# A change to a kernel

A Trainium2 kernel in raw Bass. Each change is traced through the code before it is run; then its result is given, and at the end why.

## The inputs

The reference program's inputs, by name, type and shape:

~~~text
x: float32 [1, 48, 128, 128]
L0_conv_qkv_w: float32 [144, 48]
L0_conv_dw_w: float32 [144, 1, 3, 3]
L0_conv_proj_w: float32 [48, 48]
L0_conv_temperature: float32 [1, 1, 1]
L1_conv_w_in: float32 [288, 48]
L1_conv_w_dw: float32 [288, 1, 3, 3]
L1_conv_fft_mask: float32 [288, 1, 1, 8, 5]
L1_conv_w_out: float32 [48, 144]
L2_conv_A_log: float32 [192, 192]
L2_conv_D_param: float32 [192]
L2_conv_W_B: float32 [192, 192]
L2_conv_b_B: float32 [192]
L2_conv_W_C: float32 [192, 192]
L2_conv_b_C: float32 [192]
L2_conv_W_dt: float32 [192, 192]
L2_conv_b_dt: float32 [192]
L3_conv_w1_off: float32 [48, 48, 3, 3]
L3_conv_b1_off: float32 [48]
L3_conv_w2_off: float32 [4, 48, 1, 1]
L3_conv_b2_off: float32 [4]
L3_conv_w1_mod: float32 [48, 48, 3, 3]
L3_conv_b1_mod: float32 [48]
L3_conv_w2_mod: float32 [48, 48, 1, 1]
L3_conv_b2_mod: float32 [48]
~~~

## The kernel

This version passes the check below. Parts that the changes do not touch are left out, as marked.

~~~python
import numpy as np
from contextlib import ExitStack
import concourse.bass as bass
from concourse import mybir
F32 = mybir.dt.float32
BF16 = mybir.dt.bfloat16
F16 = mybir.dt.float16
I32 = mybir.dt.int32
U32 = mybir.dt.uint32
ALU = mybir.AluOpType
ACT = mybir.ActivationFunctionType
AX = mybir.AxisListType
ds = bass.ds
C = 48
H = W = 128
NPIX = H * W
LO = slice(0, C)
HI = slice(64, 64 + C)
# ... lines 19 to 21 left out
BLK = 512
P = 128
# ... lines 24 to 26 left out
    def sb(self, name, shape, dt=F32):
        return self.ctx.enter_context(self.nc.sbuf_tensor(f"{self.tag}_{name}", shape, dt))
    def ps(self, name, shape, dt=F32):
        return self.ctx.enter_context(self.nc.psum_tensor(f"{self.tag}_{name}", shape, dt))
    def sem(self, name):
        return self.nc.alloc_semaphore(f"{self.tag}_{name}")
# ... lines 33 to 35 left out
        loaded, cleared = n.sem("loaded"), n.sem("cleared")
        block = ctx.enter_context(nc.Block())
        @block.sync
        def _(sp):
            for k in range(4):
                rows = slice(k * NPIX // 4, (k + 1) * NPIX // 4)
                sp.dma_start(image[HI, W + rows.start:W + rows.stop], x[:, rows]).then_inc(loaded, 16)
            sp.wait_ge(loaded, 64)
        @block.vector
        def _(dve):
            nc.vector.memset(image[:, 0:W], 0.0).then_inc(cleared, 1)
            nc.vector.memset(image[:, (1 + H) * W:ROWS * W], 0.0).then_inc(cleared, 1)
            nc.vector.memset(image[0:64, W:(1 + H) * W], 0.0).then_inc(cleared, 1)
            dve.wait_ge(cleared, 3)
# ... lines 50 to 72 left out
        block = ctx.enter_context(nc.Block())
# ... lines 74 to 112 left out
        def _(pe):
            pe.wait_ge(aggregated, u + 1)
            nc.tensor.matmul(avg[:, 0:1], gmean[HI, :], mv[HI, 0:1], start=True, stop=True).then_inc(group_mean, 1)
            pe.wait_ge(moments, u + 1)
            nc.tensor.matmul(avg[:, 1:2], gmean[HI, :], dev[HI, 1:2], start=True, stop=True).then_inc(group_var, 1)
        @block.scalar
        def _(act):
            act.wait_ge(step, steps + 3)
            nc.scalar.activation(sd, var, ACT.Sqrt).then_inc(root, 1)
            if write_normalised:
                act.wait_ge(step, steps + 9)
                for px in quarters[2:]:
                    nc.scalar.activation(image[LO, px], image[HI, px], ACT.Identity, bias=shift,
                                         scale=rstd).then_inc(normalised, 1)
def wait_past(eng, sem, value):
    if not isinstance(value, int) or value > 0:
        eng.wait_ge(sem, value)
# ... lines 130 to 135 left out
        rows = x_split[0:SPAN, ds((row0 + dy) * W, 4 * W)].rearrange("c (r w) -> c r w", w=W)
        o0, o1 = max(0, -dx), W - max(0, dx)
        for half in range(2):
# ... lines 139 to 144 left out
V_ONE = C
QB = 1024
KT = 128
NQB, NKT = NPIX // QB, NPIX // KT
# ... lines 149 to 154 left out
        ln = Names(nc, layer, "a")
# ... lines 156 to 177 left out
        scale = n.sb("scale", [P, 2 * C + 8])
# ... lines 179 to 182 left out
        unit = n.sb("unit", [SPAN, BLK])
# ... lines 184 to 191 left out
        loaded, prepared, cleared, made, v_sum, x_high, x_low = (n.sem(s) for s in (
            "loaded", "prepared", "cleared", "made", "v_sum", "x_high", "x_low"))
        weights_ready = n.sem("weights_ready")
        qk_conv, v_conv, squared, norms, rooted, inverse, unit_ready, hi_ready, lo_ready = (n.sem(s) for s in (
            "qk_conv", "v_conv", "squared", "norms", "rooted", "inverse", "unit_ready", "hi_ready", "lo_ready"))
# ... lines 197 to 199 left out
        block = ctx.enter_context(nc.Block())
# ... lines 201 to 219 left out
        def _(pool):
            nc.gpsimd.memset(x_split[32:64, :], 0.0).then_inc(cleared, 1)
            pool.wait_ge(cleared, 1)
            nc.gpsimd.memset(out_w[:, :], 0.0).then_inc(cleared, 1)
            nc.gpsimd.memset(k_pair[:, :], 0.0).then_inc(cleared, 1)
            nc.gpsimd.memset(values[:, :, :], 0.0).then_inc(cleared, 1)
            pool.wait_ge(cleared, 4)
            nc.gpsimd.memset(values[:, :, V_ONE:V_ONE + 1], 1.0).then_inc(cleared, 1)
# ... lines 228 to 404 left out
        block = ctx.enter_context(nc.Block())
# ... lines 406 to 441 left out
        def _(sp):
            def load(qb, slot):
                px = ds(qb * QB, QB)
                for dst, half in ((q_pair[LO], 0), (q_pair[HI], 1), (q_swap[LO], 1), (q_swap[HI], 0)):
                    sp.dma_start(dst[:, slot, :], q_halves[half, :, px]).then_inc(q_loaded[slot], 16)
            sp.wait_ge(q_cleared, 2)
            load(0, 0)
            load(1, 1)
            with sp.Fori(1, NQB // 2) as pair:
                for slot in range(2):
                    sp.wait_ge(scores_ready, (pair * 2 + slot - 1) * NKT)
                    load(pair * 2 + slot, slot)
# ... lines 454 to 616 left out
PATCH = 8
# ... lines 618 to 621 left out
SLAB = PATCH + 2
WP = W + 2
def patch_filter_layer(nc, image, gmean, norm, sems, ident, d):
    group_norm(nc, "gn1", image, gmean, norm, sems, False)
    with ExitStack() as ctx:
# ... lines 627 to 655 left out
        loaded, cleared, made = n.sem("loaded"), n.sem("cleared"), n.sem("made")
        staged, turned, turned_copied, spectrum, spectrum_copied, mixed, masked, inverted, placed, halo = (
            n.sem(s) for s in ("staged", "turned", "turned_copied", "spectrum", "spectrum_copied", "mixed", "masked",
                               "inverted", "placed", "halo"))
# ... lines 660 to 678 left out
            def _(pool):
                for t in (slab_a, slab_b, slab_c):
                    nc.gpsimd.memset(t[:, :, :, :], 0.0).then_inc(cleared, 1)
                nc.gpsimd.memset(gate_c[:, :, :], 0.0).then_inc(cleared, 1)
                nc.gpsimd.memset(w_oc[:, :], 0.0).then_inc(cleared, 1)
                nc.gpsimd.memset(acc_c[:, :, :], 0.0).then_inc(cleared, 1)
                nc.gpsimd.memset(dwc[:, :], 0.0).then_inc(cleared, 1)
                nc.gpsimd.memset(w_in[:, :], 0.0).then_inc(cleared, 1)
                nc.gpsimd.memset(spec[:, :, :], 0.0).then_inc(cleared, 1)
        with nc.Block() as block:
            @block.vector
            def _(dve):
                nc.vector.tensor_tensor(mask[:, :], mask[:, :], mask2[:, :], ALU.add).then_inc(made, 1)
                dve.wait_ge(made, 1)
                nc.vector.tensor_scalar(mask[:, :], mask[:, :], 0.5, None, ALU.mult).then_inc(made, 1)
                for t in range(9):
                    nc.vector.tensor_scalar(diag[:, t, :], ident[:, :], dwa[:, t:t + 1], None,
                                            ALU.mult).then_inc(made, 1)
                dve.wait_ge(made, 11)
        block = ctx.enter_context(nc.Block())
# ... lines 699 to 820 left out
        def _(dve):
# ... lines 822 to 856 left out
            def stage(r, hf):
# ... lines 858 to 860 left out
                dst = staged_x.rearrange("c (p y x) -> c p y x", y=PATCH, x=PATCH)
# ... lines 862 to 913 left out
def last_taps(nc, dve, k, sem, acc, slab, w):
    for t in range(9):
        src = slab[:, 0, t // 3, t % 3:t % 3 + W]
# ... lines 917 to 919 left out
        else:
            dve.wait_ge(sem, k * 9 + t)
            ins = nc.vector.scalar_tensor_tensor(out=acc[:, 0, :], in0=src, scalar=w[0:m, t:t + 1], in1=acc[:, 0, :],
                                                 op0=ALU.mult, op1=ALU.add)
        ins.then_inc(sem, 1)
WIN = 2
D = C * WIN * WIN
D1 = D - P
# ... lines 928 to 952 stand in the diff
        w_dt = n.sb("w_dt", [SPAN, 4, D])
        w_u = n.sb("w_u", [SPAN, 4, D])
        bias_bc = n.sb("bias_bc", [P, 4])
# ... lines 956 to 962 left out
        both = n.sb("both", [HALF_D, 2, BLK])
        rest = n.sb("rest", [HALF_D, 2, BLK])
        part = n.sb("part", [HALF_D, 3, 2, BLK], BF16)
        ps_b = n.ps("ps_b", [P, 4, BLK])
        ps_dt = n.ps("ps_dt", [HALF_D, 2, BLK])
# ... lines 968 to 976 stand in the diff
        def _(sp):
            sp.wait_ge(cleared, 3)
            for dst, src in ((w_bc[LO, :, :, :], d["w_bc"]), (w_dt[LO, :, :], d["w_dt"]), (w_u[LO, :, :], d["w_pick"]),
# ... lines 980 to 985 stand in the diff
                    sp.nop(nofuse=True)
                    sp.dma_start(skip_rows[half * HALF_D:(half + 1) * HALF_D, ds(i * BLK, BLK)],
                                 skip[:, :]).then_inc(stored, 16)
                    for k in range(3):
                        sp.wait_ge(split, i * 10 + half * 5 + (1, 3, 5)[k])
                        sp.nop(nofuse=True)
# ... lines 992 to 1001 stand in the diff
                def project(out, w):
                    for place in range(4):
                        rows = image[0:SPAN, ds(i * (16 * W) + W, 16 * W)].rearrange(
                            "c (y a x b) -> c a b y x", a=WIN, b=WIN, x=NT)[:, place // 2, place % 2]
                        last = nc.tensor.matmul(out.rearrange("m (y x) -> m y x", x=NT), w(place), rows,
                                                start=place == 0, stop=place == 3)
                    return last
                for half in range(2):
# ... lines 1010 to 1013 left out
                    project(ps_dt[:, half, :], lambda place: w_dt[:, place, f]).then_inc(dt_ready, 1)
                    if not first:
                        pe.wait_ge(delta_u, (i - 1) * 2 + half + 1)
                        pe.wait_ge(skipped, (i - 1) * 2 + half + 1)
                    pe.nop(nofuse=True)
# ... lines 1019 to 1025 stand in the diff
            tokens(0, True)
            with pe.Fori(1, nblk) as i:
                tokens(i, False)
        @block.scalar
        def _(act):
            def softplus_terms(src, bias, count):
                wait_past(act, exponential, count)
                nc.scalar.activation(sp_abs[:, :], src, ACT.Abs, bias=bias).then_inc(absolute, 1)
# ... lines 1034 to 1038 left out
                nc.scalar.activation(sp_ln[:, :], sp_exp[:, :], ACT.Ln, bias=1.0).then_inc(logarithm, 1)
                nc.scalar.activation(sp_pos[:, :], src, ACT.Relu, bias=bias).then_inc(positive, 1)
            def tokens(i):
                for half in range(2):
                    count = i * 4 + half * 2
                    bias = bias_dt[:, half:half + 1]
                    act.wait_ge(dt_ready, i * 2 + half + 1)
                    softplus_terms(ps_dt[:, half, :], bias, count)
                    act.wait_ge(softplus, count + 1)
                    softplus_terms(both[:, 0, :], bias, count + 1)
# ... lines 1049 to 1056 stand in the diff
                tokens(i)
        @block.vector
        def _(dve):
            def tokens(i):
                for half in range(2):
# ... lines 1062 to 1080 left out
                    nc.vector.tensor_tensor(rest[:, :, :], both[:, :, :], part[:, 0, :, :],
                                            ALU.subtract).then_inc(split, 1)
                    dve.wait_ge(split, nsplit + 2)
                    nc.vector.tensor_copy(part[:, 1, :, :], rest[:, :, :]).then_inc(split, 1)
                    dve.wait_ge(split, nsplit + 3)
                    nc.vector.tensor_tensor(rest[:, :, :], rest[:, :, :], part[:, 1, :, :],
                                            ALU.subtract).then_inc(split, 1)
                    dve.wait_ge(split, nsplit + 4)
                    nc.vector.tensor_copy(part[:, 2, :, :], rest[:, :, :]).then_inc(split, 1)
# ... lines 1090 to 1136 stand in the diff
        block = ctx.enter_context(nc.Block())
# ... lines 1138 to 1266 stand in the diff
        y_in = n.sb("y_in", [P, 2, per, D])
# ... lines 1268 to 1277 stand in the diff
                if g >= 2:
                    sp.wait_ge(turn_ready, (g - 1) * per)
                k = slice(g * per, (g + 1) * per)
                sp.dma_start(y_in[:, g % 2, :, :], y_v[:, k, :]).then_inc(loaded[g % 2], 16)
                sp.dma_start(skip[:, g % 2, :, :], skip_v[:, k, :]).then_inc(loaded[g % 2], 16)
        @block.vector
        def _(dve):
            def group_sum(g):
                dve.wait_ge(loaded[g % 2], 32 * (g // 2 + 1))
                nc.vector.scalar_tensor_tensor(out=y_in[:, g % 2, :, :].rearrange("p k f -> p (k f)"),
                                               in0=y_in[:, g % 2, :, :].rearrange("p k f -> p (k f)"),
                                               scalar=SIGMOID_1,
                                               in1=skip[:, g % 2, :, :].rearrange("p k f -> p (k f)"),
                                               op0=ALU.mult, op1=ALU.add).then_inc(summed, 1)
            for g in range(ngroup):
# ... lines 1293 to 1298 stand in the diff
                            "c (y a x b) -> c a y x b", a=WIN, b=WIN, x=NT)[:, a]
                        src = turned[:, k % 4, 2 * a:2 * a + 2, :].rearrange("c b (y x) -> c y x b", x=NT)
                        nc.vector.tensor_tensor(px, src, px, ALU.add).then_inc(added, 1)
            dve.wait_ge(added, 2 * ntile)
        @block.tensor
        def _(pe):
            for k in range(ntile):
# ... lines 1306 to 1310 left out
                for place in range(4):
                    src = y_in[:, g % 2, k % per, :].rearrange("p (c q) -> p q c", q=4)[:, place]
                    last = nc.tensor.transpose(turned[:, k % 4, place, :], src, ident[:, :])
                last.then_inc(turn_ready, 1)
HEADS = 4 + C
# ... lines 1316 to 1319 left out
def box_layer(nc, image, gmean, norm, sems, ident, d, out):
    group_norm(nc, "gn3", image, gmean, norm, sems, True)
    cells = nc.dram_tensor("cells", [NPIX, CELL], F32, kind="Internal").ap()
    with ExitStack() as layer:
        ln = Names(nc, layer, "b")
# ... lines 1325 to 1327 left out
        with ExitStack() as sums:
            columns = Names(nc, sums, "b").sb("columns", [P, C, H])
# ... lines 1330 to 1332 left out
def convolve_heads(nc, image, ident, d, heads, columns):
    with ExitStack() as ctx:
# ... lines 1335 to 1343 left out
        b1 = n.sb("b1", [SPAN, 1])
# ... lines 1345 to 1354 left out
        cleared, loaded, convolved, activated, headed, biased, staged, turned, columned, x_high, x_low, made, summed, weights_ready = (
            n.sem(s) for s in names)
        block = ctx.enter_context(nc.Block())
# ... lines 1358 to 1360 left out
        def _(sp):
            sp.wait_ge(cleared, 4)
            for dst, src in ((w1[:, :, LO], d["w1_off"]), (w1[:, :, HI], d["w1_mod"]), (b1[LO, :], d["b1_off"]),
                             (b1[HI, :], d["b1_mod"]), (w2[LO, 0:4], d["w2_off"]), (w2[HI, 4:HEADS], d["w2_mod"]),
                             (b2[:, 0:4], d["b2_off"].partition_broadcast(P)),
                             (b2[:, 4:HEADS], d["b2_mod"].partition_broadcast(P))):
                sp.dma_start(dst, src).then_inc(loaded, 16)
        @block.gpsimd
        def _(pool):
            nc.gpsimd.memset(x_split[32:64, :], 0.0).then_inc(cleared, 1)
            pool.wait_ge(cleared, 1)
            for t in (w1[:, :, :], b1[:, :], w2[:, :]):
                nc.gpsimd.memset(t, 0.0).then_inc(cleared, 1)
# ... lines 1374 to 1476 left out
        ps = n.ps("ps", [P, 4, BLK])
        set_up, loaded, down_ready, product, copied, stored = (
            n.sem(s) for s in ("set_up", "loaded", "down_ready", "product", "copied", "stored"))
        block = ctx.enter_context(nc.Block())
# ... lines 1481 to 1496 left out
        def _(dve):
            nc.vector.memset(ones[:, :], 1.0).then_inc(set_up, 1)
            dve.wait_ge(set_up, 1)
            for c in range(C):
                nc.vector.tensor_tensor_scan(out=down[:, :, c], data0=ones[:, :], data1=columns[:, c, :], initial=0.0,
                                             op0=ALU.mult, op1=ALU.add).then_inc(down_ready, 1)
            dve.wait_ge(centre_loaded, 16)
            boxes(nc, dve, ctx, centre, heads, weight, index)
        @block.tensor
        def _(pe):
            pe.wait_ge(loaded, 16)
            pe.wait_ge(down_ready, C)
            for b in range(nblk):
                if b >= 4:
                    pe.wait_ge(copied, b - 3)
                nc.tensor.matmul(ps[:, b % 4, :], tri[:, :],
                                 down[:, :, :].rearrange("p y c -> p (y c)")[:, b * BLK:(b + 1) * BLK],
                                 start=True, stop=True).then_inc(product, 1)
        @block.scalar
        def _(act):
            for b in range(nblk):
                act.wait_ge(product, b + 1)
                nc.scalar.copy(whole[:, b * BLK:(b + 1) * BLK], ps[:, b % 4, :]).then_inc(copied, 1)
# ... lines 1520 to 1528 left out
    part = n.sb("part", [P, H, 2, 2, 2])
# ... lines 1530 to 1546 left out
    then(stt(out=ends(edge, 0), in0=dev[:, 0, :, :], scalar=-MIN_OFFSET, in1=dev[:, 1, :, :],
             op0=ALU.min, op1=ALU.min))
    then(stt(out=ends(edge, 1), in0=dev[:, 0, :, :], scalar=MIN_OFFSET, in1=dev[:, 1, :, :],
             op0=ALU.max, op1=ALU.max))
    then(tt(size[:, :, :], ends(edge, 1), ends(edge, 0), ALU.subtract))
    then(stt(out=area[:, :], in0=size[:, :, 1], scalar=AREA, in1=size[:, :, 0], op0=ALU.mult, op1=ALU.mult))
# ... lines 1553 to 1580 left out
def gather_boxes(nc, image, ident, heads, weight, index, cells, out):
    with ExitStack() as ctx:
# ... lines 1583 to 1587 left out
        total = n.sb("total", [P, C])
        mean = n.sb("mean", [P, slots, C])
        ps = n.ps("ps", [C, 2, BLK])
        gathered = [n.sem(f"gathered{s}") for s in range(slots)]
        chosen, weighed, reduced, divided, turned, added, stored = (n.sem(s) for s in (
            "chosen", "weighed", "reduced", "divided", "turned", "added", "stored"))
        block = ctx.enter_context(nc.Block())
# ... lines 1595 to 1613 left out
        def _(dve):
# ... lines 1615 to 1630 left out
            def add(i, g):
                dve.wait_ge(turned, i * 2 + g + 1)
                px = ds(i * (slots * W) + g * BLK + W, BLK)
# ... lines 1634 to 1648 left out
        def _(pe):
            def rows(i, first=False):
                for g in range(2):
# ... lines 1652 to 1655 left out
                    for j in range(4):
                        last = nc.tensor.transpose(ps[:, g, j * P:(j + 1) * P], mean[:, g * 4 + j, :], ident[:, :])
# ... lines 1658 to 1662 left out
        def _(sp):
            with sp.Fori(0, niter) as i:
                for g in range(2):
                    sp.wait_ge(added, i * 2 + g + 1)
                    sp.nop(nofuse=True)
                    sp.dma_start(out[:, ds(i * (slots * W) + g * BLK, BLK)],
                                 image[HI, ds(i * (slots * W) + g * BLK + W, BLK)]).then_inc(stored, 16)
            sp.wait_ge(stored, 2 * niter * 16)
def real_fourier(m=PATCH):
    half = m // 2
# ... lines 1673 to 1676 left out
    rows, freqs = [], []
# ... lines 1678 to 1684 left out
    return np.array(rows), freqs
def constants():
    basis, _ = real_fourier()
    two = np.zeros((P, P))
    two[0:64, 0:64] = two[64:P, 64:P] = basis
# ... lines 1690 to 1704 stand in the diff
            pick[c, place, c, place] = 1
    pick = pick.reshape(C, 4, D)
    return {
        "gmean": group,
# ... lines 1709 to 1715 stand in the diff
        "fourier_fwd": np.ascontiguousarray(two.T).astype(np.float32),
    }
def mix_order(a, axis):
    a = np.moveaxis(a, axis, -1)
    out = np.zeros(a.shape[:-1] + (MIX,), a.dtype)
# ... lines 1721 to 1725 left out
def host_layout(i):
    f = np.ascontiguousarray
    _, freqs = real_fourier()
    fm = i["L1_conv_fft_mask"].reshape(2 * HID, PATCH, PATCH // 2 + 1)
    mirror = [(-ky % PATCH if kx in (0, PATCH // 2) else ky, kx) for ky, kx in freqs]
    def by_place(w):
        return w.T.reshape(C, 4, -1)
# ... lines 1733 to 1741 stand in the diff
    return {
        "w1_off": conv(i["L3_conv_w1_off"]),
        "w1_mod": conv(i["L3_conv_w1_mod"]),
        "b1_off": f(i["L3_conv_b1_off"].reshape(C, 1)),
        "b1_mod": f(i["L3_conv_b1_mod"].reshape(C, 1)),
# ... lines 1747 to 1767 left out
def program(nc, d, out):
    with ExitStack() as ctx:
        n = Names(nc, ctx, "k")
        image = n.sb("image", [P, ROWS * W])
        norm = n.sb("norm", [P, 2])
        gmean = n.sb("gmean", [SPAN, SPAN])
        ident = n.sb("ident", [P, P])
        loaded = n.sem("loaded")
        with nc.Block() as block:
            @block.sync
            def _(sp):
                sp.dma_start(gmean[:, :], d["gmean"]).then_inc(loaded, 16)
                sp.dma_start(ident[:, :], d["ident"]).then_inc(loaded, 16)
                sp.wait_ge(loaded, 32)
# ... lines 1782 to 1798 left out
~~~

## The check

Each version is built for the chip and then run in the instruction-level simulator with its race detector on. The run must end, and the outputs must be finite and agree with the reference within bounds. A version can fail by a data race, a semaphore race, a deadlock, NaN or inf, wrong values, a read of memory that it has not written, or a refusal by the build. The simulator fills memory that was never written with NaN and refuses most reads of bytes that still belong to an earlier tile. The race detector takes semaphore waits and drains, with what follows from them, as order. Queue order serves between TensorE's matmuls and transposes, except in the row-tile case below; on another engine it does not order a compute instruction's write after an earlier compute instruction's read, whatever the distance. It also counts as data races, when nothing orders them, two engines on one PSUM bank and 32-partition quadrant, reads included; two matmuls from different row tiles of one tiling mode into one bank and quadrant; and two Pool instructions in which different Q7 cores both read or both write the same 16 partitions, the cores being counted from each operand's start partition. A wait on an engine's compute instruction covers its earlier compute instructions. Most reads of SBUF or PSUM bytes last written under another tensor's name are refused, padding included.

## Change 1, to the kernel above

~~~diff
--- before.py
+++ after.py
@@ -928,25 +928,31 @@
 NT = H // WIN
 L = NT * NT
 HALF_D = D // 2
-NPAIR = D // 2
+GD = 6
+NG = D // GD
 CH = 1024
 NCH = L // CH
-QTR = CH // 4
-STEPS = 3 * NCH
-LAG = 3
+SLOTS = GD + GD // 2
+STEPS = SLOTS * NCH
+TB = 32
+UNIT = GD * TB
+UNITS_Y = CH // P
+ROWS_G = GD * 2 * 3
+HALF_K = P // 2
 SIGMOID_1 = float(1.0 / (1.0 + np.exp(-1.0)))
 def scan_layer(nc, image, gmean, norm, sems, ident, d):
     group_norm(nc, "gn2", image, gmean, norm, sems, True)
     parts = nc.dram_tensor("parts", [D, 2, 3, L], BF16, kind="Internal").ap()
     y_rows = nc.dram_tensor("y_rows", [D, L], F32, kind="Internal").ap()
     skip_rows = nc.dram_tensor("skip_rows", [D, L], F32, kind="Internal").ap()
+    kept_image = nc.dram_tensor("kept_image", [C, NPIX], F32, kind="Internal").ap()
     with ExitStack() as layer:
         ln = Names(nc, layer, "s")
-        b_c = [ln.sb(name, [P, L]) for name in ("b0", "b1", "c0", "c1")]
-        project_tokens(nc, image, d, b_c, parts, skip_rows)
-        scan(nc, d, b_c, parts, y_rows)
-    add_scan(nc, image, ident, y_rows, skip_rows)
-def project_tokens(nc, image, d, b_c, parts, skip_rows):
+        b_c = [ln.sb(name, [P, L]) for name in ("b0", "b1", "c0", "c_even", "c_odd")]
+        project_tokens(nc, image, d, b_c, parts, skip_rows, kept_image)
+        scan(nc, image, d, b_c, parts, y_rows)
+    add_scan(nc, image, ident, y_rows, skip_rows, kept_image)
+def project_tokens(nc, image, d, b_c, parts, skip_rows, kept_image):
     with ExitStack() as ctx:
         n = Names(nc, ctx, "t")
         w_bc = n.sb("w_bc", [SPAN, 4, 4, P])
@@ -968,9 +974,9 @@
         ps_u = n.ps("ps_u", [HALF_D, 2, BLK])
         names = ("loaded", "bc_ready", "bc_copied", "dt_ready", "u_ready", "absolute", "exponential", "logarithm",
                  "positive", "softplus", "delta_u", "split", "stored",
-                 "skipped", "cleared")
+                 "skipped", "cleared", "kept")
         (loaded, bc_ready, bc_copied, dt_ready, u_ready, absolute, exponential, logarithm, positive, softplus,
-         delta_u, split, stored, skipped, cleared) = (n.sem(s) for s in names)
+         delta_u, split, stored, skipped, cleared, kept) = (n.sem(s) for s in names)
         block = ctx.enter_context(nc.Block())
         nblk = L // BLK
         @block.sync
@@ -980,6 +986,9 @@
                              (bias_bc[:, :], d["b_bc"]), (bias_dt[:, :], d["b_dt"]),
                              (skip_w[:, :], d["skip"])):
                 sp.dma_start(dst, src).then_inc(loaded, 16)
+            for k in range(4):
+                rows = slice(k * NPIX // 4, (k + 1) * NPIX // 4)
+                sp.dma_start(kept_image[:, rows], image[HI, W + rows.start:W + rows.stop]).then_inc(kept, 16)
             with sp.Fori(0, nblk) as i:
                 for half in range(2):
                     sp.wait_ge(skipped, i * 2 + half + 1)
@@ -992,10 +1001,15 @@
                         dst = parts[half * HALF_D:(half + 1) * HALF_D, :, k, ds(i * BLK, BLK)]
                         sp.dma_start(dst, part[:, k, :, :]).then_inc(stored, 16)
             sp.wait_ge(stored, 16 * 8 * nblk)
+            sp.wait_ge(kept, 64)
         @block.gpsimd
         def _(pool):
             for t in (w_bc[:, :, :, :], w_dt[:, :, :], w_u[:, :, :]):
                 nc.gpsimd.memset(t, 0.0).then_inc(cleared, 1)
+            for k, t in enumerate((b_c[3][HALF_K:P, :], b_c[4][0:HALF_K, :])):
+                pool.wait_ge(cleared, 3 + k)
+                nc.gpsimd.memset(t, 0.0).then_inc(cleared, 1)
+            pool.wait_ge(cleared, 5)
         @block.tensor
         def _(pe):
             def tokens(i, first):
@@ -1019,7 +1033,7 @@
                     project(ps_u[:, half, :], lambda place: w_u[:, place, f]).then_inc(u_ready, 1)
                 for k in range(4):
                     if not first:
-                        pe.wait_ge(bc_copied, (i - 1) * 4 + k + 1)
+                        pe.wait_ge(bc_copied, (i - 1) * 5 + (1, 2, 3, 5)[k])
                     pe.nop(nofuse=True)
                     project(ps_b[:, k, :], lambda place: w_bc[:, place, k, :]).then_inc(bc_ready, 1)
             pe.wait_ge(loaded, 96)
@@ -1049,8 +1063,13 @@
                 for k in range(4):
                     act.wait_ge(bc_ready, i * 4 + k + 1)
                     act.nop(nofuse=True)
-                    nc.scalar.activation(b_c[k][:, ds(i * BLK, BLK)], ps_b[:, k, :], ACT.Identity,
-                                         bias=bias_bc[:, k:k + 1]).then_inc(bc_copied, 1)
+                    if k < 3:
+                        nc.scalar.activation(b_c[k][:, ds(i * BLK, BLK)], ps_b[:, k, :], ACT.Identity,
+                                             bias=bias_bc[:, k:k + 1]).then_inc(bc_copied, 1)
+                    else:
+                        for to, part_k in ((3, slice(0, HALF_K)), (4, slice(HALF_K, P))):
+                            nc.scalar.activation(b_c[to][part_k, ds(i * BLK, BLK)], ps_b[part_k, k, :], ACT.Identity,
+                                                 bias=bias_bc[part_k, k:k + 1]).then_inc(bc_copied, 1)
             act.wait_ge(loaded, 96)
             tokens(0)
             with act.Fori(1, nblk) as i:
@@ -1090,47 +1109,53 @@
             tokens(0)
             with dve.Fori(1, nblk) as i:
                 tokens(i)
-def scan(nc, d, b_c, parts, y_rows):
+def scan(nc, image, d, b_c, parts, y_rows):
     with ExitStack() as ctx:
         n = Names(nc, ctx, "h")
-        decay = n.sb("decay", [P, NPAIR * 3])
-        spread = n.sb("spread", [P, 2, 3, P], BF16)
-        spread_f = n.sb("spread_f", [12, 2, 3, P])
-        gather = n.sb("gather", [P, 3, 2])
+        decay = n.sb("decay", [P, NG * SLOTS])
+        spread = n.sb("spread", [P, 2, SLOTS, P], BF16)
+        diagonal = n.sb("diagonal", [P, TB])
+        pick = n.sb("pick", [P, 4])
         rows = n.sb("rows", [P, 2, CH], BF16)
-        drive = n.sb("drive", [P, 3, CH])
-        state = n.sb("state", [P, 3, 2, CH])
-        read = n.sb("read", [P, 3, CH])
-        y_sb = n.sb("y_sb", [P, 2, QTR])
+        state_odd = n.sb("state_odd", [P, SLOTS, CH])
+        y_sb = n.sb("y_sb", [P, 2, UNIT])
+        room = [image[:, W + k * CH:W + (k + 1) * CH] for k in range(NPIX // CH)]
+        state_even = image[:, W:W + SLOTS * CH].rearrange("p (s t) -> p s t", t=CH)
+        state = [state_even, state_odd[:, :, :]]
+        drive, du_sb = room[SLOTS:SLOTS + 3], room[SLOTS + 3:SLOTS + 6]
+        masked = [room[SLOTS + 6][:, k * 2 * UNIT:(k + 1) * 2 * UNIT] for k in range(2)]
+        spread_f = state_odd[0:ROWS_G, 0:2 * SLOTS * P // CH + 1, :].rearrange("p s t -> p (s t)")[:, 0:2 * SLOTS * P]
         keep = n.ps("keep", [P, 2, CH])
         du = n.ps("du", [P, CH])
-        y = n.ps("y", [P, QTR])
+        y = n.ps("y", [P, BLK])
+        picked = n.ps("picked", [P, BLK])
         loaded, decayed, negated = n.sem("loaded"), n.sem("decayed"), n.sem("negated")
         y_stored = [n.sem("y_stored0"), n.sem("y_stored1")]
         rows_loaded = [n.sem("rows_loaded0"), n.sem("rows_loaded1")]
-        names = ("delta_ready", "du_ready", "keep_ready", "drive_ready", "state_ready", "read_ready", "summed",
-                 "y_copied")
-        (delta_ready, du_ready, keep_ready, drive_ready, state_ready, read_ready, summed,
+        names = ("delta_ready", "du_ready", "du_copied", "keep_ready", "drive_ready", "state_ready", "unit_ready",
+                 "extracted", "selected", "y_copied")
+        (delta_ready, du_ready, du_copied, keep_ready, drive_ready, state_ready, unit_ready, extracted, selected,
          y_copied) = (n.sem(s) for s in names)
         with nc.Block() as block:
             @block.sync
             def _(sp):
-                for dst, src in ((decay[:, :], d["a_log"]), (spread_f[:, :, :, :], d["spread"]),
-                                 (gather[:, :, :], d["gather"])):
+                for dst, src in ((decay[:, :], d["a_log"]), (spread_f, d["spread"]), (diagonal[:, :], d["diagonal"]),
+                                 (pick[:, :], d["pick"])):
                     sp.dma_start(dst, src).then_inc(loaded, 16)
-                sp.wait_ge(loaded, 48)
+                sp.wait_ge(loaded, 64)
             @block.scalar
             def _(act):
-                act.wait_ge(loaded, 48)
+                act.wait_ge(loaded, 64)
                 nc.scalar.activation(decay[:, :], decay[:, :], ACT.Exp).then_inc(decayed, 1)
             @block.vector
             def _(dve):
-                dve.wait_ge(loaded, 48)
+                dve.wait_ge(loaded, 64)
                 nc.vector.memset(spread[:, :, :, :], 0.0).then_inc(negated, 1)
                 nc.vector.memset(rows[:, :, :], 0.0).then_inc(negated, 1)
-                nc.vector.memset(y[:, :], 0.0).then_inc(negated, 1)
+                nc.vector.memset(picked[:, :], 0.0).then_inc(negated, 1)
                 dve.wait_ge(negated, 3)
-                nc.vector.tensor_copy(spread[0:12, :, :, :], spread_f[:, :, :, :]).then_inc(negated, 1)
+                nc.vector.tensor_copy(spread[0:ROWS_G, :, :, :].rearrange("p a s m -> p (a s m)"),
+                                      spread_f).then_inc(negated, 1)
                 dve.wait_ge(decayed, 1)
                 nc.vector.tensor_scalar(decay[:, :], decay[:, :], -1.0, None, ALU.mult).then_inc(negated, 1)
                 dve.wait_ge(negated, 5)
@@ -1138,129 +1163,202 @@
         halves = [slice(h * BLK, (h + 1) * BLK) for h in range(CH // BLK)]
         @block.sync
         def _(sp):
-            def load(pair, c):
-                wait_past(sp, delta_ready, pair * STEPS + 3 * (c - 1))
-                src = parts[ds(pair * 2, 2), :, :, c * CH:(c + 1) * CH].rearrange("f a p l -> (f a p) l")
-                sp.dma_start(rows[0:12, c % 2, :], src).then_inc(rows_loaded[c % 2], 16)
-            def store(pair, c):
-                sp.wait_ge(y_copied, pair * NCH + c + 1)
+            def load(g, c):
+                wait_past(sp, delta_ready, g * STEPS + SLOTS * (c - 1))
+                wait_past(sp, du_ready, g * STEPS + SLOTS * (c - 1))
+                sp.nop(nofuse=True)
+                src = parts[ds(g * GD, GD), :, :, c * CH:(c + 1) * CH].rearrange("f a p l -> (f a p) l")
+                sp.dma_start(rows[0:ROWS_G, c % 2, :], src).then_inc(rows_loaded[c % 2], 16)
+            def store(g, c, half):
+                sp.wait_ge(y_copied, (g * NCH + c) * 2 + half + 1)
+                sp.nop(nofuse=True)
                 for q in range(4):
-                    t0 = c * CH + q * QTR
-                    sp.dma_start(y_rows[ds(pair * 2, 2), t0:t0 + QTR],
-                                 y_sb[32 * q:32 * q + 2, c % 2, :]).then_inc(y_stored[c % 2], 16)
-            def pair_chunks(pair, first=False):
+                    t0 = c * CH + half * BLK + q * P
+                    dst = y_rows[ds(g * GD, GD), t0:t0 + P].rearrange("f (b t) -> b f t", t=TB)
+                    sp.dma_start(dst, y_sb[32 * q:32 * q + 4, half, :].rearrange(
+                        "b (f t) -> b f t", t=TB)).then_inc(y_stored[half], 16)
+            def group(g, first=False):
                 for c in range(NCH):
-                    load(pair, c)
+                    if not (first and c < 2):
+                        load(g, c)
                     if c >= 2:
-                        store(pair, c - 2)
+                        for half in range(2):
+                            store(g, c - 2, half)
                     elif not first:
-                        store(pair - 1, NCH + c - 2)
-            pair_chunks(0, first=True)
-            with sp.Fori(1, NPAIR) as pair:
-                pair_chunks(pair)
+                        for half in range(2):
+                            store(g - 1, NCH + c - 2, half)
+            load(0, 0)
+            load(0, 1)
+            group(0, first=True)
+            with sp.Fori(1, NG) as g:
+                group(g)
             for c in range(NCH - 2, NCH):
-                store(NPAIR - 1, c)
+                for half in range(2):
+                    store(NG - 1, c, half)
             for stored in y_stored:
-                sp.wait_ge(stored, NPAIR * NCH // 2 * 64)
+                sp.wait_ge(stored, NG * NCH * 64)
         @block.tensor
         def _(pe):
-            def broadcast(pair, k):
-                s, c, tile = pair * STEPS + k, k // 3, k % 3
-                if tile == 0:
-                    pe.wait_ge(rows_loaded[c % 2], (pair * (NCH // 2) + c // 2 + 1) * 16)
-                wait_past(pe, drive_ready, s)
+            def delta(g, k):
+                s, c, slot = g * STEPS + k, k // SLOTS % NCH, k % SLOTS
+                if slot == 0:
+                    pe.wait_ge(rows_loaded[c % 2], (g * (NCH // 2) + k // SLOTS // 2 + 1) * 16)
+                wait_past(pe, state_ready, s - 1)
+                pe.nop(nofuse=True)
                 for cols in halves:
-                    last = nc.tensor.matmul(du[:, cols], spread[:, 1, tile, :], rows[:, c % 2, cols],
+                    last = nc.tensor.matmul(keep[:, k % 2, cols], spread[:, 0, slot, :], rows[:, c % 2, cols],
+                                            start=True, stop=True)
+                last.then_inc(delta_ready, 1)
+            def delta_u(g, k):
+                s, c, slot = g * STEPS + k, k // SLOTS % NCH, k % SLOTS
+                if slot == 0:
+                    pe.wait_ge(rows_loaded[c % 2], (g * (NCH // 2) + k // SLOTS // 2 + 1) * 16)
+                wait_past(pe, du_copied, s)
+                pe.nop(nofuse=True)
+                for cols in halves:
+                    last = nc.tensor.matmul(du[:, cols], spread[:, 1, slot, :], rows[:, c % 2, cols],
                                             start=True, stop=True)
                 last.then_inc(du_ready, 1)
-                wait_past(pe, state_ready, s - 1)
-                for cols in halves:
-                    last = nc.tensor.matmul(keep[:, k % 2, cols], spread[:, 0, tile, :], rows[:, c % 2, cols],
-                                            start=True, stop=True)
-                last.then_inc(delta_ready, 1)
-            def total(pair, k):
-                s, tile = pair * STEPS + k, k % 3
-                if tile == 0:
-                    wait_past(pe, y_copied, pair * NCH + k // 3)
-                pe.wait_ge(read_ready, s + 1)
-                for q in range(4):
-                    last = nc.tensor.matmul(y[32 * q:32 * q + 2, :], gather[:, tile, :],
-                                            read[:, k % 3, q * QTR:(q + 1) * QTR], start=tile == 0, stop=tile == 2)
-                last.then_inc(summed, 1)
-            def pair_steps(pair, first=False):
+            def unit(g, c, q):
+                h = state[c % 2]
+                w = (g * NCH + c) * UNITS_Y + q
+                if q == 0:
+                    pe.wait_ge(state_ready, (g * NCH + c + 1) * SLOTS)
+                if q % 2 == 0:
+                    wait_past(pe, extracted, (g * NCH + c) * (UNITS_Y // 2) + q // 2)
+                pe.nop(nofuse=True)
+                half_d = GD // 2
+                for stat, d0, d1, s0 in ((2, 0, GD, 0), (3, 0, half_d, GD), (4, half_d, GD, GD)):
+                    for tb in range(4):
+                        t0 = q * P + tb * TB
+                        part = slice(tb * TB, (tb + 1) * TB)
+                        out = y[part, (q % 2) * UNIT + d0 * TB:(q % 2) * UNIT + d1 * TB].rearrange("p (f t) -> p f t", t=TB)
+                        last = nc.tensor.matmul(out, b_c[stat][:, c * CH + t0:c * CH + t0 + TB],
+                                                h[:, s0:s0 + d1 - d0, t0:t0 + TB], start=stat == 2, stop=stat == 4)
+                last.then_inc(unit_ready, 1)
+            def select(g, c, i):
+                e = (g * NCH + c) * (UNITS_Y // 2) + i
+                pe.wait_ge(extracted, e + 1)
+                if i % 2 == 0:
+                    wait_past(pe, y_copied, (g * NCH + c) * 2 + i // 2)
+                pe.nop(nofuse=True)
+                for j in range(2):
+                    q = (2 * i + j) % 4
+                    last = nc.tensor.matmul(picked[32 * q:32 * q + 4, 0:UNIT], pick[:, :],
+                                            masked[i % 2][:, j * UNIT:(j + 1) * UNIT], start=True, stop=True)
+                last.then_inc(selected, 1)
+            def slot_steps(g, c, k, first=False):
+                if not (first and c == 0):
+                    gy, cy = (g, c - 1) if c else (g - 1, NCH - 1)
+                    if k % 2 == 0 and k >= 2:
+                        select(gy, cy, k // 2 - 1)
+                    if k < UNITS_Y:
+                        unit(gy, cy, k)
+            def group(g, first=False, last=False):
                 for k in range(STEPS):
-                    broadcast(pair, k)
-                    if k >= LAG:
-                        total(pair, k - LAG)
-                    elif not first:
-                        total(pair - 1, STEPS + k - LAG)
-            pair_steps(0, first=True)
-            with pe.Fori(1, NPAIR) as pair:
-                pair_steps(pair)
-            for k in range(STEPS - LAG, STEPS):
-                total(NPAIR - 1, k)
+                    if not last or k + 1 < STEPS:
+                        delta(g, k + 1)
+                    slot_steps(g, k // SLOTS, k % SLOTS, first)
+                    if not last or k + 2 < STEPS:
+                        delta_u(g, k + 2)
+            delta_u(0, 0)
+            delta(0, 0)
+            delta_u(0, 1)
+            group(0, first=True)
+            with pe.Fori(1, NG - 1) as g:
+                group(g)
+            group(NG - 1, last=True)
+            for k in range(SLOTS):
+                slot_steps(NG, 0, k)
         @block.scalar
         def _(act):
-            def copy_y(pair, c):
-                act.wait_ge(summed, pair * STEPS + 3 * c + 3)
-                wait_past(act, y_stored[c % 2], (pair * (NCH // 2) + c // 2) * 64)
-                nc.scalar.copy(y_sb[:, c % 2, :], y[:, :]).then_inc(y_copied, 1)
-            def pair_steps(pair, first=False):
+            def copy_du(g, k):
+                s = g * STEPS + k
+                act.wait_ge(du_ready, s + 1)
+                wait_past(act, drive_ready, s - 2)
+                act.nop(nofuse=True)
+                nc.scalar.copy(du_sb[k % 3], du[:, :]).then_inc(du_copied, 1)
+            def exponential(g, k):
+                s = g * STEPS + k
+                act.wait_ge(delta_ready, s + 1)
+                act.nop(nofuse=True)
+                nc.scalar.activation(keep[:, k % 2, :], keep[:, k % 2, :], ACT.Exp,
+                                     scale=decay[:, ds(g * SLOTS + k // STEPS * SLOTS + k % SLOTS, 1)]).then_inc(keep_ready, 1)
+            def copy_y(g, c, half):
+                m = (g * NCH + c) * 2 + half
+                act.wait_ge(selected, 2 * m + 2)
+                wait_past(act, y_stored[half], (g * NCH + c) * 64)
+                act.nop(nofuse=True)
+                nc.scalar.copy(y_sb[:, half, :], picked[:, 0:UNIT]).then_inc(y_copied, 1)
+            def group(g, first=False, last=False):
                 for k in range(STEPS):
-                    act.wait_ge(delta_ready, pair * STEPS + k + 1)
-                    act.nop(nofuse=True)
-                    nc.scalar.activation(keep[:, k % 2, :], keep[:, k % 2, :], ACT.Exp,
-                                         scale=decay[:, ds(pair * 3 + k % 3, 1)]).then_inc(keep_ready, 1)
-                    if k % 3 == 2 and k > 2:
-                        copy_y(pair, k // 3 - 1)
-                    elif k == 2 and not first:
-                        copy_y(pair - 1, NCH - 1)
-            pair_steps(0, first=True)
-            with act.Fori(1, NPAIR) as pair:
-                pair_steps(pair)
-            copy_y(NPAIR - 1, NCH - 1)
+                    if not last or k + 2 < STEPS:
+                        copy_du(g, k + 2)
+                    if not last or k + 1 < STEPS:
+                        exponential(g, k + 1)
+                    c, slot = k // SLOTS, k % SLOTS
+                    if slot in (5, 8) and not (first and c == 0):
+                        gy, cy = (g, c - 1) if c else (g - 1, NCH - 1)
+                        copy_y(gy, cy, (slot - 5) // 3)
+            copy_du(0, 0)
+            exponential(0, 0)
+            copy_du(0, 1)
+            group(0, first=True)
+            with act.Fori(1, NG - 1) as g:
+                group(g)
+            group(NG - 1, last=True)
+            for half in range(2):
+                copy_y(NG - 1, NCH - 1, half)
         @block.vector
         def _(dve):
-            def drives(pair, k):
-                s, c, tile = pair * STEPS + k, k // 3, k % 3
-                dve.wait_ge(du_ready, s + 1)
-                b = b_c[1 if tile == 2 else 0]
-                nc.vector.tensor_tensor(drive[:, k % 3, :], du[:, :], b[:, c * CH:(c + 1) * CH],
-                                        ALU.mult).then_inc(drive_ready, 1)
-            def recur(pair, k):
-                s, c, tile = pair * STEPS + k, k // 3, k % 3
-                wait_past(dve, read_ready, s - 5)
+            def recur(g, k):
+                s, c, slot = g * STEPS + k, k // SLOTS, k % SLOTS
+                if slot == 0:
+                    wait_past(dve, unit_ready, (g * NCH + c - 1) * UNITS_Y)
                 dve.wait_ge(drive_ready, s + 1)
                 dve.wait_ge(keep_ready, s + 1)
-                initial = 0.0 if c == 0 else state[:, tile, 1 - c % 2, CH - 1:CH]
-                nc.vector.tensor_tensor_scan(out=state[:, tile, c % 2, :], data0=keep[:, k % 2, :],
-                                             data1=drive[:, k % 3, :], initial=initial, op0=ALU.mult,
+                dve.nop(nofuse=True)
+                initial = 0.0 if c == 0 else state[1 - c % 2][:, slot, CH - 1:CH]
+                nc.vector.tensor_tensor_scan(out=state[c % 2][:, slot, :], data0=keep[:, k % 2, :],
+                                             data1=drive[k % 3], initial=initial, op0=ALU.mult,
                                              op1=ALU.add).then_inc(state_ready, 1)
-            def pair_steps(pair, first=False):
+            def extract(g, c, i):
+                e = (g * NCH + c) * (UNITS_Y // 2) + i
+                dve.wait_ge(unit_ready, (g * NCH + c) * UNITS_Y + 2 * i + 2)
+                wait_past(dve, selected, e - 1)
+                dve.nop(nofuse=True)
+                split = "p (f t) -> p f t"
+                nc.vector.tensor_tensor(masked[i % 2].rearrange(split, t=TB), y[:, 0:2 * UNIT].rearrange(split, t=TB),
+                                        diagonal[:, :].unsqueeze(1).broadcast_to([P, 2 * GD, TB]),
+                                        ALU.mult).then_inc(extracted, 1)
+            def slot_extract(g, c, slot, first=False):
+                if slot % 2 == 0 and slot >= 2 and not (first and c == 0):
+                    gy, cy = (g, c - 1) if c else (g - 1, NCH - 1)
+                    extract(gy, cy, slot // 2 - 1)
+            def group(g, first=False):
                 for k in range(STEPS):
-                    drives(pair, k)
-                    if k >= 1:
-                        recur(pair, k - 1)
-                    elif not first:
-                        recur(pair - 1, STEPS - 1)
-            pair_steps(0, first=True)
-            with dve.Fori(1, NPAIR) as pair:
-                pair_steps(pair)
-            recur(NPAIR - 1, STEPS - 1)
+                    slot_extract(g, k // SLOTS, k % SLOTS, first)
+                    recur(g, k)
+            group(0, first=True)
+            with dve.Fori(1, NG) as g:
+                group(g)
+            for slot in range(SLOTS):
+                slot_extract(NG, 0, slot)
         @block.gpsimd
         def _(pool):
-            def pair_steps(pair):
+            def group(g):
                 for k in range(STEPS):
-                    s, c, tile = pair * STEPS + k, k // 3, k % 3
-                    pool.wait_ge(state_ready, s + 1)
-                    wait_past(pool, summed, s - 2)
-                    cc = b_c[3 if tile == 2 else 2]
-                    nc.gpsimd.tensor_tensor(read[:, k % 3, :], state[:, tile, c % 2, :], cc[:, c * CH:(c + 1) * CH],
-                                            ALU.mult).then_inc(read_ready, 1)
-            pair_steps(0)
-            with pool.Fori(1, NPAIR) as pair:
-                pair_steps(pair)
-def add_scan(nc, image, ident, y_rows, skip_rows):
+                    s, c, slot = g * STEPS + k, k // SLOTS, k % SLOTS
+                    pool.wait_ge(du_copied, s + 1)
+                    wait_past(pool, state_ready, s - 2)
+                    pool.nop(nofuse=True)
+                    b = b_c[0 if slot < GD else 1]
+                    nc.gpsimd.tensor_tensor(drive[k % 3], du_sb[k % 3], b[:, c * CH:(c + 1) * CH],
+                                            ALU.mult).then_inc(drive_ready, 1)
+            group(0)
+            with pool.Fori(1, NG) as g:
+                group(g)
+def add_scan(nc, image, ident, y_rows, skip_rows, kept_image):
     ntile, per = L // P, 4
     with ExitStack() as ctx:
         n = Names(nc, ctx, "w")
@@ -1268,10 +1366,16 @@
         skip = n.sb("skip", [P, 2, per, D])
         turned = n.ps("turned", [C, 4, 4, P])
         loaded = [n.sem("loaded0"), n.sem("loaded1")]
+        returned = [n.sem(f"returned{k}") for k in range(4)]
         summed, turn_ready, added = n.sem("summed"), n.sem("turn_ready"), n.sem("added")
         block = ctx.enter_context(nc.Block())
         y_v, skip_v = (t.rearrange("d l -> (d l)").rearrange("(k p f) -> p k f", p=P, f=D) for t in (y_rows, skip_rows))
         ngroup = ntile // per
+        @block.scalar
+        def _(act):
+            for k in range(4):
+                px = slice(k * NPIX // 4, (k + 1) * NPIX // 4)
+                act.dma_start(image[HI, W + px.start:W + px.stop], kept_image[:, px]).then_inc(returned[k], 16)
         @block.sync
         def _(sp):
             for g in range(ngroup):
@@ -1293,6 +1397,8 @@
                 group_sum(g)
                 for t in range(per):
                     k = g * per + t
+                    if k % (ntile // 4) == 0:
+                        dve.wait_ge(returned[k // (ntile // 4)], 16)
                     dve.wait_ge(turn_ready, k + 1)
                     for a in range(WIN):
                         px = image[HI, W + k * 4 * W:W + (k + 1) * 4 * W].rearrange(
@@ -1690,15 +1796,16 @@
     pixel = (np.arange(W, dtype=np.float32) + np.float32(0.5)) / np.float32(W) * np.float32(2) - np.float32(1)
     group = np.zeros((SPAN, SPAN), np.float32)
     group[64:, 64:] = np.kron(np.eye(C // 3), np.full((3, 3), 1 / 3))
-    spread = np.zeros((2, 2, 3, 2, 3, P), np.float32)
-    gather = np.zeros((P, 3, 2), np.float32)
-    for f in range(2):
+    spread = np.zeros((GD, 2, 3, 2, SLOTS, P), np.float32)
+    for f in range(GD):
+        low, columns = (f, slice(0, HALF_K)) if f < GD // 2 else (f - GD // 2, slice(HALF_K, P))
         for kind in range(2):
             spread[f, kind, :, kind, f, :] = 1
-            spread[f, kind, :, kind, 2, f * D1:(f + 1) * D1] = 1
-        gather[:, f, f] = 1
-        gather[f * D1:(f + 1) * D1, 2, f] = 1
-    spread = spread.reshape(12, 2, 3, P)
+            spread[f, kind, :, kind, GD + low, columns] = 1
+    spread = spread.reshape(ROWS_G, 2 * SLOTS * P)
+    place_in_block = np.arange(P)
+    diagonal = (place_in_block[:, None] % TB == np.arange(TB)[None, :]).astype(np.float32)
+    block_of = (place_in_block[:, None] // TB == np.arange(4)[None, :]).astype(np.float32)
     pick = np.zeros((C, 4, C, 4), np.float32)
     for c in range(C):
         for place in range(4):
@@ -1709,7 +1816,8 @@
         "ident": np.eye(P, dtype=np.float32),
         "fourier_inv": two.astype(np.float32),
         "spread": spread,
-        "gather": gather,
+        "diagonal": diagonal,
+        "pick": block_of,
         "w_pick": pick,
         "triangle": np.triu(np.ones((P, P), np.float32)),
         "centre": np.ascontiguousarray(np.stack(np.broadcast_arrays(pixel[:, None], pixel[None, :]), -1)),
@@ -1733,9 +1841,9 @@
     def tiles(w):
         return np.stack([w[..., 0:P], np.concatenate([w[..., P:D]] * 2, -1)], -2)
     a = i["L2_conv_A_log"]
-    first = a[:, 0:P].reshape(NPAIR, 2, P)
-    last = a[:, P:D].reshape(NPAIR, 1, P)
-    a_log = np.concatenate([first, last], 1).reshape(3 * NPAIR, P).T
+    first = a[:, 0:P].reshape(NG, GD, P)
+    last = a[:, P:D].reshape(NG, 2, GD // 2, D1).transpose(0, 2, 1, 3).reshape(NG, GD // 2, P)
+    a_log = np.concatenate([first, last], 1).reshape(NG * SLOTS, P).T
     w_b, w_c = tiles(by_place(i["L2_conv_W_B"])), tiles(by_place(i["L2_conv_W_C"]))
     b_b, b_cc = tiles(i["L2_conv_b_B"]), tiles(i["L2_conv_b_C"])
     conv = lambda w: f(w.transpose(1, 2, 3, 0).reshape(C, 9, C))
~~~

### Trace

1. The hunks, in order.
 - Constants: GD=6, NG=32, SLOTS=9, STEPS=36, UNIT=192, UNITS_Y=8, ROWS_G=36 (D=192, L=4096, NCH=4).
 - `scan_layer`: DRAM `kept_image`; `b_c` grows to five tiles.
 - `project_tokens`: semaphore `kept`, four saving DMAs, two Pool memsets, five `bc_copied` increments per block.
 - `scan` setup: views of `image` and `state_odd`, PSUM `picked`, new constants.
 - `scan` engines: all five queues rewritten.
 - `add_scan`: ACT DMAs restore `image[HI]`, with `returned`.
 - Host: `spread`, `diagonal`, `pick`, `a_log`.

2. Does it fit? SBUF in `scan`: image 69632 (136 rows), b_c 81920, state_odd 36864, spread 4608, rows 4096, y_sb 1536, decay 1152, small ones about 1.1 KB: about 200.9 KB of the about 208 KiB that the Trainium skill's SBUF page leaves on trn2. PSUM: keep 4 banks, du 2, y 1, picked 1, exactly 8. Both fit. Semaphores grow by about seven; the total stands partly in omitted lines.

3. Do the views overlap? `room` has 16 chunks of 1024: state_even 0–8, drive 9–11, du_sb 12–14, masked in 15 at 0:384 and 384:768. They are disjoint, inside NPIX, and carry the name `image` throughout. `spread_f` takes 2304 of 3072 columns of `state_odd`; its reader, the `tensor_copy`, is covered by `dve.wait_ge(negated, 5)` before the block ends.

4. The saved image. `kept` reaches 64 and SP waits for it before the projection ends, hence before any scan write to `image`. `image[HI]` is only read in that stage. Closed by `sp.wait_ge(kept, 64)`.

5. Pool memsets of `b_c[3][64:128]` and `b_c[4][0:64]`: a start partition of 64 gives core 0 the partitions 64–79 that core 4 wrote for `w_u`. `pool.wait_ge(cleared, 3 + k)` gives waits 3 then 4, so each core shift is ordered; SP's own wait for 3 is still met only by the first three. ACT writes the complementary halves. In PE, `(i - 1) * 5 + (1, 2, 3, 5)[k]` matches ACT's increments: bank 3 is rewritten only after both copies.

6. Is every read byte written? `spread` and `rows` are memset in full, then 36 rows filled. `picked` is memset in full, because matmuls write 4 partitions per quadrant and `copy_y` reads 128. `y` loses its memset, but four 32-partition blocks and two 192-column halves cover `y[:, 0:384]` before each extraction.

7. `rows`. Load(0,0) and (0,1) are free; load(0,2) waits for 9 of both `delta_ready` and `du_ready`; load(1,0) waits for 36-9=27, the end of chunk 2 in that slot. PE waits (g*2 + k//9//2 + 1)*16; for k=36 that is (g*2+3)*16 on slot 0, the next group's first load.

8. The pipeline, first trips. PE: u0, d0, u1 (du_copied 1), d1, u2 (2), d2 (state_ready 1), u3 (3). ACT: cu0, e0, cu1, cu2, e1, cu3 (drive_ready 1), e2. Pool's drive 0 needs du_copied 1; recur 0 needs e0 and drive 0. Each awaited item is issued before its waiter. `keep[k%2]` is rewritten after state_ready s-1, so recur s-2 has read it; `du` after du_copied s; `du_sb` after drive_ready s-2, drive s-3 done; `drive` after state_ready s-2, recur s-3 done.

9. Is the scan's `initial` ordered on DVE? VectorE's queue order is not enough for a read after write. Recur s waits keep_ready s+1, whose exponential followed delta s, which waited for state_ready s-1. Recur s-9 is therefore complete, and its own read of the slot being overwritten too.

10. State buffers against PE. At slot 0 of global chunk G, DVE waits unit_ready (G-1)*8, all units through chunk G-2, the last readers of that parity. The units of G-2 were issued during chunk G-1 slots 0–7: no cycle. `unit` q=0 waits for (G+1)*9 states; their exponentials and drives are already issued by then.

11. Bank `y`. Even q waits extracted 4G+q//2; extraction i waits unit_ready 8G+2i+2. Odd q shares the bank, but the extraction needs that unit first, so PE and DVE never meet there. Would start flags damage the even half? The Trainium skill's PSUM page says the first-matmul flag clears bits over a bank and quadrant, not data; the even unit's group is finished, so its values stay. Within a unit, stat 2 starts each quadrant over 192 columns and stats 3 and 4 add to 0:96 and 96:192. Columns 0:96 end without `stop`, which that page says has no effect on hardware. All operands have K=128, so no row tiles differ.

12. `masked` and `picked`. Extract e waits selected e-1, so select e-2 has read that buffer. Select i=0 waits y_copied 2G, i=2 waits 2G+1. ACT copies at slots 5 and 8, after selects at PE slots 4 and 8. At PE slot 6, select 2 needs ACT's slot 5 copy, which follows cu7 and e6, issued at PE step 5. At slot 8, ACT's cu10 needs u10 behind select 3, which needs extract 3, behind recur 7: all earlier work. No circle.

13. Stores. `copy_y` of chunk G waits y_stored G*64; SP issues store(G-1) in iteration G+1 after load(G+1), whose wait is 9G. Two halves, four DMAs, 64 per chunk, total NG*NCH*64. The next store on a half follows the full count, so no count mixes DMAs.

14. Tails. PE peels group 31 without k=36, 37; `slot_steps(NG, 0, k)` runs units 0–7 and selects 0–3, DVE's tail extracts four, ACT copies two halves. Counts agree. k=36 in `exponential` uses column g*9+9; `k % 2` and `k % 3` stay in phase since 36 divides by both.

15. Values. Partition p, column (f,t) holds C at p times state at t; `diagonal` keeps p%32==t and `pick` sums each 32-block to four rows, stored as "f (b t) -> b f t". Slots 6–8 hold feature low in partitions 0–63 and low+3 above; `spread`, `a_log`'s transpose, c_even for f 0–2 and c_odd for 3–5 agree.

16. `add_scan`: each k covers 512 pixels; k=0,8,16,24 wait returned[0..3], exactly the quarters. Image partitions 48–63 keep finite scan remains; gn3 rewrites LO. Omitted lines decide whether 48–63 are read later.

17. Legality: Pool sees only SBUF; extract and scan each take one PSUM tensor input; moving sizes are at most 512.

18. No fault was found. The riskiest access is the reuse of `image` as state storage; `sp.wait_ge(kept, 64)` and the `returned` waits close it. Remaining risk is in unseen builder limits and omitted readers. A pass is forecast.

Verdict before the run: it passes the check (chance of passing: 80 in 100).

### Result

The version passed the check.

## Why change 1 passed

A near version failed with a data race:

~~~text
RaceCondition: Serialization hazard (Pool instruction with Q7 core 4 writing SBUF partitions 64-79 then Pool instruction with Q7 core 0 writing SBUF partitions 64-79): the earlier instruction is Pool instruction #2118 and engine Pool is only synchronized with Pool instructions through #2115 when the current instruction issues; two Q7 cores both reading, or both writing, the same 16 SBUF partitions at the same time can corrupt data and hang the Pool engine (seen on trn2 hardware). Make the Pool engine wait for the earlier instruction's completion before it issues the current one.
Earlier instruction:
[cut]
~~~

From that version to this one:

~~~diff
--- before.py
+++ after.py
@@ -1005,5 +1005,8 @@
         @block.gpsimd
         def _(pool):
-            for t in (w_bc[:, :, :, :], w_dt[:, :, :], w_u[:, :, :], b_c[3][HALF_K:P, :], b_c[4][0:HALF_K, :]):
+            for t in (w_bc[:, :, :, :], w_dt[:, :, :], w_u[:, :, :]):
+                nc.gpsimd.memset(t, 0.0).then_inc(cleared, 1)
+            for k, t in enumerate((b_c[3][HALF_K:P, :], b_c[4][0:HALF_K, :])):
+                pool.wait_ge(cleared, 3 + k)
                 nc.gpsimd.memset(t, 0.0).then_inc(cleared, 1)
             pool.wait_ge(cleared, 5)
~~~

The place that could most easily have broken is Pool's start in `project_tokens`. The memset of `w_u` starts at partition 0, so core 4 writes partitions 64-79. The next one, `b_c[3][HALF_K:P, :]`, starts at partition 64, and since cores are counted from the operand's start, core 0 writes those same partitions. `b_c[4][0:HALF_K, :]` then starts at 0 again and shifts the cores back.

The near version issued all five memsets in one loop, with only `pool.wait_ge(cleared, 5)` at the end. Its message names core 4 writing partitions 64-79, then core 0 writing them, with nothing making Pool wait for the earlier instruction. That fits the step from `w_u` to `b_c[3]`; the pair is likely, since the operands are cut off.

In this version `pool.wait_ge(cleared, 3 + k)` stands before each shifted memset: 3 covers the three weight memsets, 4 covers `b_c[3]`. The rule comes from the message and the stated check; the Trainium skill's GPSIMD page adds that consecutive Pool instructions are no barrier between Q7 cores.

The reuse of `image` is closed separately by `sp.wait_ge(kept, 64)` before the scan and by the four `returned` waits before the additions.

On a chip. No chip run of this version is shown, and a pass in the simulator leaves that open.

The trace in hindsight. The forecast was right. Step 5 decided it: it named core 0 against core 4 on partitions 64-79 and closed it with waits of 3 and then 4, the lines that the near version lacks. Step 18 ranked the reuse of `image` as riskiest; the near run shows the memset order as a demonstrated break.

Step 8's "`keep[k%2]` is rewritten after state_ready s-1, so recur s-2 has read it" holds: a wait for value s-1 covers recur 0 to s-2. 

Step 2's semaphore total and step 16's later readers of partitions 48-63 rested on left-out lines; the pass settles both for this check.

To carry over. When a Pool memset whose operand starts at partition 64 joins a run of memsets starting at 0, check for a completion wait at each change of start partition, since a single wait after the last one orders none of them.
